# A change to a kernel

A Trainium2 kernel in raw Bass for eight cores. Each change is traced through the code before it is run; then its result is given, and at the end why.

## The inputs

The reference program's inputs, by name, type and shape, before any split over the cores:

~~~text
dense_ctx: float32 [512, 16]
ids: int32 [512, 39]
tbl_0: float32 [125000, 16]
tbl_1: float32 [1000, 16]
tbl_2: float32 [125000, 16]
tbl_3: float32 [125000, 16]
tbl_4: float32 [125000, 16]
tbl_5: float32 [125000, 16]
tbl_6: float32 [1250, 16]
tbl_7: float32 [1250, 16]
tbl_8: float32 [12500, 16]
tbl_9: float32 [1250, 16]
tbl_10: float32 [1000, 16]
tbl_11: float32 [12500, 16]
tbl_12: float32 [125000, 16]
tbl_13: float32 [125000, 16]
tbl_14: float32 [1000, 16]
tbl_15: float32 [1250, 16]
tbl_16: float32 [12500, 16]
tbl_17: float32 [1000, 16]
tbl_18: float32 [125000, 16]
tbl_19: float32 [12500, 16]
tbl_20: float32 [125000, 16]
tbl_21: float32 [125000, 16]
tbl_22: float32 [125000, 16]
tbl_23: float32 [125000, 16]
tbl_24: float32 [1000, 16]
tbl_25: float32 [125000, 16]
tbl_26: float32 [1000, 16]
tbl_27: float32 [12500, 16]
tbl_28: float32 [125000, 16]
tbl_29: float32 [12500, 16]
tbl_30: float32 [1250, 16]
tbl_31: float32 [1250, 16]
tbl_32: float32 [1000, 16]
tbl_33: float32 [1250, 16]
tbl_34: float32 [1250, 16]
tbl_35: float32 [12500, 16]
tbl_36: float32 [1250, 16]
tbl_37: float32 [12500, 16]
tbl_38: float32 [1250, 16]
W_top1: float32 [400, 512]
b_top1: float32 [512]
W_top2: float32 [512, 256]
b_top2: float32 [256]
W_top3: float32 [256, 1]
L0_rec_W0: float32 [128, 1521]
L0_rec_b0: float32 [128]
L0_rec_W1: float32 [128, 4992]
L0_rec_b1: float32 [128]
L0_rec_W2: float32 [128, 4992]
L0_rec_b2: float32 [128]
~~~

## The kernel

This version passes the check below. Parts that the changes do not touch are left out, as marked.

~~~python
from contextlib import ExitStack
import numpy as np
import concourse.bass as bass
from concourse import mybir
ALU = mybir.AluOpType
ACT = mybir.ActivationFunctionType
AX_X = mybir.AxisListType.X
F32 = mybir.dt.float32
F32R = mybir.dt.float32r
I32 = mybir.dt.int32
CORES = 8
P = 128
BANK = 512
BATCH, F, D = 512, 39, 16
H = 128
B = BATCH // CORES
TILE_B = P // D
TILES = B // TILE_B
SINGLES = 2
GATHERS = 3
GATHER_F = F // GATHERS
ROWS = TILE_B * GATHER_F
GROUP = P // F
GROUP_ROWS = GROUP * F
GROUPS = (TILES - SINGLES) // GROUP
GROUP_AT = SINGLES * GATHERS
NGATHER = GROUP_AT + GROUPS * TILE_B
UNITS = SINGLES + GROUPS
def unit_of(t):
    return t if t < SINGLES else SINGLES + (t - SINGLES) // GROUP
def tiles_of(u):
    first = u if u < SINGLES else SINGLES + (u - SINGLES) * GROUP
    return first, first + (1 if u < SINGLES else GROUP)
def gathers_of(u):
    first = u * GATHERS if u < SINGLES else GROUP_AT + (u - SINGLES) * TILE_B
    return first, first + (GATHERS if u < SINGLES else TILE_B)
NDELTA = (F + 1) // 2
PAIRS = NDELTA * F
CHUNK_DELTAS = P // F
PAIR_ROWS = CHUNK_DELTAS * F
PAIR_CHUNKS = -(-NDELTA // CHUNK_DELTAS)
PAD_PAIRS = PAIR_CHUNKS * PAIR_ROWS
QUAD_PARTS = [[(0, 2), (2, 4), (4, PAIR_CHUNKS)], [(0, 4), (4, PAIR_CHUNKS)]]
WRAPPED = F + NDELTA - 1
WRAPPED_ROWS = F + PAIR_CHUNKS * CHUNK_DELTAS - 1
JC = BANK // H
CHUNKS = -(-F // JC)
FIELDS = [list(range(c * JC, min(F, c * JC + JC))) for c in range(CHUNKS)]
VBANKS = 5
LAST_G2_BANK = (TILES * CHUNKS - VBANKS) % VBANKS
ACT_CHUNKS = [[1, 3, 5, 7, 9]] * (TILES - 1) + [[0, 2, 4, 6, 8]]
DVE_CHUNKS = [[c for c in range(CHUNKS) if c not in a] for a in ACT_CHUNKS]
NPROD = max(len(a) for a in ACT_CHUNKS)
G2_FIRST = 12
G2_FIELDS = [(0, G2_FIRST), (G2_FIRST, F + 1)]
FE = F + 1
K_TOP = 3
N1, N2 = 512, 256
M1, M2 = N1 // P, N2 // P
WIDE = 96
COL_B0, COL_B2, COL_BT1 = 0, 1, 2
COL_BT2 = COL_BT1 + M1
COL_WT3 = COL_BT2 + M2
NCOLS = COL_WT3 + M2
CONST_IDENT, CONST_TILE = 0, P
CONST_BSEL = CONST_TILE + TILE_B
CONST_JSEL = CONST_BSEL + TILE_B
CONST_FOLD = CONST_JSEL + GATHER_F
NCONST = CONST_FOLD + WIDE
X0_AT = PAIR_CHUNKS * P
SIDE_X1, SIDE_G2 = 0, P
TURN_AT = 0
FORM_AT = 4
Z1_AT = 5
PRODUCTS_AT = [0, 8] + [6] * (TILES - 2)
FINISH_AT = [0, 5, 5] + [4] * (TILES - 3)
G2_AT = 9
LAYER0_FROM = [2, 4] + [2] * (TILES - 2)
LAYER0_PARTS = [range(0, 3), range(3, 5), range(5, 7)]
SPREAD_IN = {2: 2, 4: 3}
W2_FROM = 1
W1_AHEAD = [2] * 4 + [4] * (CHUNKS - 4)
B1_AT = 4
WARM = [16, 4, 1, 0]
GATHER_STEPS = [0, 5, 5, TILE_B]
def w2_chunks(t):
    c = 2 * (t - W2_FROM)
    return (c, c + 1) if 0 <= c < CHUNKS else ()
def parts_done(t, n):
    return sum(len(QUAD_PARTS[u]) for u in range(t)) + n
def x0_done(u):
    return 2 * min(u, SINGLES) + max(u - SINGLES, 0) + 1
def dve_chunk(t, c):
    return c in DVE_CHUNKS[t]
def sums_done(t, c):
    before = sum(len(FIELDS[x]) for u in range(t) for x in DVE_CHUNKS[u])
    return before + sum(len(FIELDS[x]) for x in DVE_CHUNKS[t] if x <= c)
def muls_done(t, k):
    before = sum(len(FIELDS[x]) for u in range(t) for x in ACT_CHUNKS[u])
    return before + sum(len(FIELDS[x]) for x in ACT_CHUNKS[t][:k + 1])
def pool_chunks(t):
    return len(ACT_CHUNKS[t]) - (t == TILES - 1)
def partials_done(t, i):
    return sum(len(ACT_CHUNKS[u]) for u in range(t)) + i
def build_program():
    return bass.Bass("TRN2", target_bir_lowering=False)
def bass_dlrm(nc, table, index, consts, cols, w0, b1, w1, w2, dense, wt1_h, wt1_d, wt2_h, y):
    ctx = ExitStack()
    with ctx:
        def sb(name, shape, dt=F32):
            return ctx.enter_context(nc.sbuf_tensor(name, shape, dt))
        def sem(name):
            return ctx.enter_context(nc.semaphore(name))
        index_raw = sb("index_raw", [GROUP_ROWS, 2, NGATHER], I32)
        row_of = sb("row_of", [GROUP_ROWS, NGATHER], I32)
        const_sb = sb("const_sb", [P, NCONST])
        col_sb = sb("col_sb", [P, NCOLS])
        ident = const_sb[:, CONST_IDENT:CONST_IDENT + P]
        tile_mask = const_sb[:, CONST_TILE:CONST_TILE + TILE_B]
        sample_mask = const_sb[0:ROWS, CONST_BSEL:CONST_BSEL + TILE_B]
        parts_fold = const_sb[:, CONST_FOLD:CONST_FOLD + WIDE]
        field_select = const_sb[0:ROWS, CONST_JSEL:CONST_JSEL + GATHER_F]
        b1_row = sb("b1_row", [P, H])
        emb = sb("emb", [GROUP_ROWS, NGATHER, D])
# ... lines 125 to 130 left out
        x0_rows = nc.dram_tensor("x0_rows", (TILES - SINGLES, WRAPPED_ROWS, P), F32, kind="Internal").ap()
# ... lines 132 to 134 left out
        w_raw = sb("w_raw", [P, F * H])
        w1_hi = sb("w1_hi", [P, F * H], F32R)
        w1_lo = sb("w1_lo", [P, F * H], F32R)
        w2_parts = sb("w2_parts", [P, 2, F * H], F32R)
        x1_hi = sb("x1_hi", [P, TILES, P], F32R)
        x1_lo = sb("x1_lo", [P, TILES, P], F32R)
        acc = sb("acc", [P, 2, 2 * H])
        prod = sb("prod", [P, NPROD, JC * H])
        partial = sb("partial", [P, 2, JC * H])
        x2 = sb("x2", [P, 2, H])
        g2_parts = sb("g2_parts", [P, FE, 2, B], F32R)
        z2 = sb("z2", [P, WIDE])
        b0_x16 = sb("b0_x16", [P, 1])
        b2_x16 = sb("b2_x16", [P, 1])
        z1_raw = sb("z1_raw", [P, B])
        z1 = sb("z1", [P, WIDE])
        z3_parts = sb("z3_parts", [2 * B, 2 * H])
        z3 = sb("z3", [P, WIDE])
        dense_sb = sb("dense_sb", [D, WIDE])
        wt1 = sb("wt1", [P, K_TOP, N1])
# ... lines 155 to 159 left out
        v = ctx.enter_context(nc.psum_tensor("v", [P, VBANKS, BANK], F32))
        quad_ps = ctx.enter_context(nc.psum_tensor("quad_ps", [P, 2 * BANK], F32))
        side = ctx.enter_context(nc.psum_tensor("side", [P, BANK], F32))
        x0_ps = [v[:, VBANKS - 1, 0:F] if u == 1 else quad_ps[:, X0_AT:X0_AT + GROUP_ROWS] for u in range(UNITS)]
        def quad_part_ps(t, a, b):
            if t == 0 and a < QUAD_PARTS[0][0][1]:
                return v[0:PAIR_ROWS, 1, a * P:b * P]
            return quad_ps[0:PAIR_ROWS, a * P:b * P]
        idle_ps = v[:, 0, 0:P]
        x1_ps = [side[:, SIDE_X1:SIDE_X1 + P] if t < SINGLES else quad_ps[:, 0:P] for t in range(TILES)]
        g2_ps = [side[:, SIDE_G2:SIDE_G2 + TILE_B * FE]] * (TILES - 1) + [v[:, LAST_G2_BANK, 0:TILE_B * FE]]
        h1_ps = [quad_ps[:, (c // 2) * BANK + (c % 2) * WIDE:][:, 0:WIDE] for c in range(M1)]
        z3_parts_ps, z3_ps = v[:, (LAST_G2_BANK + 1) % VBANKS, 0:2 * H], side[:, 0:WIDE]
        h2_ps = [v[:, (LAST_G2_BANK + 2 + c) % VBANKS, 0:WIDE] for c in range(M2)]
        y_ps = v[0:1, (LAST_G2_BANK + 2 + M2) % VBANKS, 0:WIDE]
        s_index, s_const, s_cols, s_b1, s_w0 = (sem(n) for n in ("s_index", "s_const", "s_cols", "s_b1", "s_w0"))
        s_w1 = [sem(f"s_w1_{c}") for c in range(CHUNKS)]
        s_w2 = [sem(f"s_w2_{c}") for c in range(0, CHUNKS, 2)]
        s_top, s_out = sem("s_top"), sem("s_out")
        s_field = [[sem(f"s_field{u}_{n}") for n in range(GATHERS)] for u in range(SINGLES)]
        s_gathered = [sem(f"s_gathered{u}") for u in range(SINGLES, UNITS)]
# ... lines 181 to 184 left out
        s_zeros = sem("s_zeros")
        s_w0_sum = sem("s_w0_sum")
        s_w1_hi, s_w1_lo = sem("s_w1_hi"), sem("s_w1_lo")
        s_w2_hi = sem("s_w2_hi")
        s_w2_lo_pool, s_w2_lo_dve = sem("s_w2_lo_pool"), sem("s_w2_lo_dve")
        s_scaled = sem("s_scaled")
        s_emb_spread = sem("s_emb_spread")
        s_x0_ps = sem("s_x0_ps")
# ... lines 193 to 206 left out
        s_joined = sem("s_joined")
        s_x2 = sem("s_x2")
        s_g2_ps = sem("s_g2_ps")
        s_g2_hi, s_g2_lo = sem("s_g2_hi"), sem("s_g2_lo")
        s_g2_last_hi = sem("s_g2_last_hi")
        s_z2 = sem("s_z2")
        s_z1_full = sem("s_z1_full")
        s_z3_parts_ps, s_z3_parts = sem("s_z3_parts_ps"), sem("s_z3_parts")
        s_z3_ps, s_z3 = sem("s_z3_ps"), sem("s_z3")
        s_h1_ps, s_h2_ps, s_y_ps = sem("s_h1_ps"), sem("s_h2_ps"), sem("s_y_ps")
        s_h1_act, s_h1_dve, s_h2_act, s_h2_dve = (sem(n) for n in ("s_h1_act", "s_h1_dve", "s_h2_act", "s_h2_dve"))
        s_y = sem("s_y")
        def chunk_cols(c):
            return slice(FIELDS[c][0] * H, (FIELDS[c][-1] + 1) * H)
        block = ctx.enter_context(nc.Block())
        @block.sync
        def _(sp):
            sp.dma_start(index_raw[:, :, :], index).then_inc(s_index, 16)
            sp.dma_start(const_sb[:, :], consts).then_inc(s_const, 16)
            sp.dma_start(w0_raw[:, :, :], w0).then_inc(s_w0, 16)
            sp.dma_start(col_sb[:, :], cols).then_inc(s_cols, 16)
            for c in range(CHUNKS):
                if c >= W1_AHEAD[c]:
                    sp.wait_ge(s_w1[c - W1_AHEAD[c]], 16)
                if c == B1_AT:
                    sp.dma_start(b1_row[:, :], b1.broadcast_to([P, H])).then_inc(s_b1, 16)
                sp.dma_start(w_raw[:, chunk_cols(c)], w1[:, chunk_cols(c)]).then_inc(s_w1[c], 16)
            def lay_w2(c):
                a, b = FIELDS[c][0] * H, (FIELDS[c + 1][-1] + 1) * H
                sp.wait_ge(s_w1_lo, c + 2)
                sp.dma_start(w_raw[:, a:b], w2[:, a:b]).then_inc(s_w2[c // 2], 16)
            def lay_rows(t):
                u = unit_of(t)
                row = (t - tiles_of(u)[0]) * F
                g, h = gathers_of(u)
                sp.wait_ge(s_gathered[u - SINGLES], 16 * TILE_B)
                for at, n in ((0, F), (F, WRAPPED_ROWS - F)):
                    sp.dma_start(x0_rows[t - SINGLES, at:at + n, :].rearrange("j (g d) -> j g d", d=D),
                                 emb[row:row + n, g:h, :]).then_inc(s_x0_rows[t - SINGLES], 16)
            def lay_pairs(t):
                rows = x0_rows[t - SINGLES, :, :]
                sp.wait_ge(s_x0_rows[t - SINGLES], 32)
                if t - 2 >= SINGLES:
                    sp.wait_ge(s_quad_rows, t - 1 - SINGLES)
                else:
                    sp.wait_ge(s_w0_sum, 1)
                first = bass.AP(tensor=rows.tensor, offset=rows.offset, ap=[[0, CHUNK_DELTAS], [P, F], [1, P]])
                sp.dma_start(pair_first[:, t % 2, :], first).then_inc(s_pairs[t - SINGLES], 16)
                for e in range(CHUNK_DELTAS):
                    second = bass.AP(tensor=rows.tensor, offset=rows.offset + e * P,
                                     ap=[[P, F], [CHUNK_DELTAS * P, PAIR_CHUNKS], [1, P]])
                    sp.dma_start(pair_second[e * F:(e + 1) * F, t % 2, :].rearrange("j (c p) -> j c p", p=P),
                                 second).then_inc(s_pairs[t - SINGLES], 16)
            for t in range(SINGLES, TILES):
                first, end = tiles_of(unit_of(t))
                if t == first:
                    lay_rows(t)
                lay_pairs(t)
                if t == first:
                    for other in range(first + 1, end):
                        lay_rows(other)
                if 2 * (t - SINGLES) < CHUNKS:
                    lay_w2(2 * (t - SINGLES))
            sp.wait_ge(s_zeros, 1)
            sp.dma_start(dense_sb[:, 0:B], dense).then_inc(s_top, 16)
            sp.dma_start(wt1_dense[:, :], wt1_d).then_inc(s_top, 16)
            sp.dma_start(wt1[:, :, :], wt1_h).then_inc(s_top, 16)
            sp.dma_start(wt2[:, :, :], wt2_h).then_inc(s_top, 16)
            sp.wait_ge(s_y, 1)
            sp.dma_start(y, y_row[:, :]).then_inc(s_out, 16)
            sp.wait_ge(s_out, 16)
        @block.gpsimd
        def _(pool):
            def gather(u, first=0, end=None):
                a, b = gathers_of(u)
                rows = ROWS if u < SINGLES else GROUP_ROWS
                for g in range(a + first, b if end is None else a + end):
                    nc.gpsimd.indirect_dma_start(
                        emb[0:rows, g, :], None, table,
                        bass.IndirectOffsetOnAxis(row_of[0:rows, g:g + 1], 0)).then_inc(
                            s_field[u][g - a] if u < SINGLES else s_gathered[u - SINGLES], 16)
            def spread_x0(t):
                pool.wait_ge(s_x0, x0_done(t))
                pool.wait_ge(s_ready, 1)
                nc.gpsimd.tensor_tensor(
                    spread[:, t, :, 0:F], tile_mask.unsqueeze(2).broadcast_to([P, TILE_B, F]),
                    x0[:, t, 0:F].unsqueeze(1).broadcast_to([P, TILE_B, F]), ALU.mult).then_inc(s_spread, 1)
            def sum_products(t):
                into, last = partial[:, t % 2, :], pool_chunks(t) - 1
                for k in range(1, last + 1):
                    w = len(FIELDS[ACT_CHUNKS[t][k]]) * H
                    if k > 1:
                        pool.wait_ge(s_partial, partials_done(t, k - 1))
                    elif t >= 2:
                        pool.wait_ge(s_x2, t - 1)
                    pool.wait_ge(s_mul, muls_done(t, k))
                    out = prod[:, last, :] if t == TILES - 1 and k == last else into
                    nc.gpsimd.tensor_tensor(out[:, 0:w], prod[:, 0, 0:w] if k == 1 else into[:, 0:w],
                                            prod[:, k, 0:w], ALU.add).then_inc(s_partial, 1)
                if t < TILES - 1:
                    pool.wait_ge(s_partial, partials_done(t, last))
                    nc.gpsimd.tensor_tensor(into[:, 0:2 * H], into[:, 0:2 * H], into[:, 2 * H:4 * H],
                                            ALU.add).then_inc(s_partial, 1)
            def w2_low(c):
                pool.wait_ge(s_w2_hi, c + 1)
                nc.gpsimd.tensor_tensor(w2_parts[:, 1, chunk_cols(c)], w_raw[:, chunk_cols(c)],
                                        w2_parts[:, 0, chunk_cols(c)].bitcast(F32), ALU.subtract).then_inc(s_w2_lo_pool, 1)
            for one in (z1, z2, z3, dense_sb):
                nc.gpsimd.memset(one[:, B:WIDE], 0.0)
            for several in (h1, h2):
                ins = nc.gpsimd.memset(several[:, :, B:WIDE], 0.0)
            ins.then_inc(s_zeros, 1)
            pool.wait_ge(s_index, 16)
            nc.gpsimd.tensor_tensor(row_of[:, :], index_raw[:, 0, :], index_raw[:, 1, :], ALU.add).then_inc(s_row_of, 1)
            pool.wait_ge(s_row_of, 1)
            for u in range(UNITS - 1):
                gather(u)
            pool.wait_ge(s_const, 16)
            for t in range(TILES):
                if t < SINGLES:
                    spread_x0(t)
                if t < len(GATHER_STEPS) - 1:
                    gather(UNITS - 1, GATHER_STEPS[t], GATHER_STEPS[t + 1])
                if t > 0 and w2_chunks(t - 1):
                    w2_low(w2_chunks(t - 1)[0])
                sum_products(t)
        @block.scalar
        def _(act):
            def w1_high(c):
                act.wait_ge(s_w1[c], 16)
                nc.scalar.activation(w1_hi[:, chunk_cols(c)], w_raw[:, chunk_cols(c)], ACT.Copy).then_inc(s_w1_hi, 1)
            def copy_x0(u):
                a, b = tiles_of(u)
                formed = x0_ps[u][:, 0:(b - a) * F].rearrange("p (t j) -> p t j", j=F)
                act.wait_ge(s_x0_ps, u + 1)
                nc.scalar.activation(x0[:, a:b, 0:F], formed, ACT.Copy).then_inc(s_x0, 1)
                if u < SINGLES:
                    nc.scalar.activation(x0[:, a:b, F:WRAPPED], formed[:, :, 0:WRAPPED - F], ACT.Copy).then_inc(s_x0, 1)
            def spread_part(u, n):
                a, b = tiles_of(u)
                if n == 0:
                    act.wait_ge(s_ready, 1)
                    act.wait_ge(s_x0, x0_done(u))
                nc.scalar.activation(spread[:, a:b, n, 0:F], x0[:, a:b, 0:F], ACT.Copy,
                                     scale=tile_mask[:, n:n + 1]).then_inc(s_spread_group, 1)
            def copy_quad(t):
                for part, (a, b) in enumerate(QUAD_PARTS[t]):
                    act.wait_ge(s_quad_ps, parts_done(t, part + 1))
                    nc.scalar.activation(quad[:, t % 2, a * P:b * P], quad_part_ps(t, a, b), ACT.Copy).then_inc(s_quad, 1)
            def x1_high(t):
                if t == 0:
                    act.wait_ge(s_cols, 16)
                act.wait_ge(s_x1_ps, t + 1)
                nc.scalar.activation(x1_hi[:, t, :], x1_ps[t], ACT.Identity,
                                     bias=col_sb[:, COL_B0:COL_B0 + 1]).then_inc(s_x1_hi, 1)
            def products(t, c):
                k = ACT_CHUNKS[t].index(c)
                act.wait_ge(s_v, t * CHUNKS + c + 1)
                if t > 0:
                    act.wait_ge(s_partial, partials_done(t - 1, max(k, 1)))
                for x, j in enumerate(FIELDS[c]):
                    nc.scalar.activation(prod[:, k, x * H:(x + 1) * H],
                                         v[:, (t * CHUNKS + c) % VBANKS, x * H:(x + 1) * H],
                                         ACT.Copy, scale=x0[:, t, j:j + 1]).then_inc(s_mul, 1)
            def g2_high(t):
                act.wait_ge(s_g2_ps, t + 1)
                nc.scalar.activation(g2_parts[:, :, 0, t * TILE_B:(t + 1) * TILE_B],
                                     g2_ps[t].rearrange("p (b j) -> p j b", b=TILE_B), ACT.Copy).then_inc(s_g2_hi, 1)
            def w2_high(c):
                act.wait_ge(s_w2[c // 2], 16)
                nc.scalar.activation(w2_parts[:, 0, chunk_cols(c)], w_raw[:, chunk_cols(c)], ACT.Copy).then_inc(s_w2_hi, 1)
            for c in range(2):
                w1_high(c)
            copy_x0(0)
# ... lines 381 to 388 left out
            nc.scalar.mul(b0_x16[:, :], col_sb[:, COL_B0:COL_B0 + 1], float(D)).then_inc(s_scaled, 1)
            nc.scalar.mul(b2_x16[:, :], col_sb[:, COL_B2:COL_B2 + 1], float(D)).then_inc(s_scaled, 1)
            for t in range(TILES):
                for c in range(CHUNKS):
# ... lines 393 to 399 left out
                        x1_high(t + 1)
                    if not dve_chunk(t, c):
                        products(t, c)
                    if c == 8:
                        for e in w2_chunks(t):
                            w2_high(e)
                    if (t, c) == (TILES - 1, Z1_AT):
                        act.wait_ge(s_z1, TILES)
                        act.wait_ge(s_scaled, 2)
                        nc.scalar.activation(z1[:, 0:B], z1_raw[:, :], ACT.Identity,
                                             bias=b0_x16[:, 0:1]).then_inc(s_z1_full, 1)
                if t > 0:
                    g2_high(t - 1)
            act.wait_ge(s_z3_parts_ps, 1)
            nc.scalar.activation(z3_parts[:, :], z3_parts_ps, ACT.Copy).then_inc(s_z3_parts, 1)
            act.wait_ge(s_z3_ps, 1)
            nc.scalar.activation(z3[:, 0:B], z3_ps[:, 0:B], ACT.Identity, bias=b2_x16[:, 0:1]).then_inc(s_z3, 1)
            act.wait_ge(s_h1_ps, 1)
            for c in range(M1 // 2):
                nc.scalar.activation(h1[:, c, 0:B], h1_ps[c][:, 0:B], ACT.Relu,
                                     bias=col_sb[:, COL_BT1 + c:COL_BT1 + c + 1]).then_inc(s_h1_act, 1)
            act.wait_ge(s_h2_ps, 1)
            nc.scalar.activation(h2[:, 0, 0:B], h2_ps[0][:, 0:B], ACT.Relu, bias=col_sb[:, COL_BT2:COL_BT2 + 1]).then_inc(s_h2_act, 1)
            act.wait_ge(s_y_ps, 1)
            nc.scalar.activation(y_row[:, :], y_ps[:, 0:B], ACT.Copy).then_inc(s_y, 1)
        @block.vector
        def _(dve):
            def w1_low(c):
                dve.wait_ge(s_w1_hi, c + 1)
                nc.vector.tensor_tensor(w1_lo[:, chunk_cols(c)], w_raw[:, chunk_cols(c)], w1_hi[:, chunk_cols(c)].bitcast(F32),
                                        ALU.subtract).then_inc(s_w1_lo, 1)
            def spread_emb(t):
                if t == 0:
                    dve.wait_ge(s_const, 16)
                for n in range(GATHERS):
                    dve.wait_ge(s_field[t][n], 16)
                    nc.vector.tensor_tensor(
                        emb_spread[:, t, n, :, :],
                        emb[0:ROWS, t * GATHERS + n, :].unsqueeze(1).broadcast_to([ROWS, TILE_B, D]),
                        sample_mask.unsqueeze(2).broadcast_to([ROWS, TILE_B, D]), ALU.mult).then_inc(s_emb_spread, 1)
# ... lines 440 to 448 left out
            def row_products(t):
                dve.wait_ge(s_pairs[t - SINGLES], 16 * (1 + CHUNK_DELTAS))
                dve.wait_ge(s_x1_ps, t - 1)
                nc.vector.tensor_tensor(
                    quad[:, t % 2, :].rearrange("q (c p) -> q c p", p=P),
                    pair_second[:, t % 2, :].rearrange("q (c p) -> q c p", p=P),
                    pair_first[:, t % 2, :].unsqueeze(1).broadcast_to([PAIR_ROWS, PAIR_CHUNKS, P]),
                    ALU.mult).then_inc(s_quad_rows, 1)
            def x1_low(t):
                dve.wait_ge(s_x1_hi, t + 1)
                nc.vector.scalar_tensor_tensor(out=x1_lo[:, t, :], in0=x1_ps[t], scalar=col_sb[:, COL_B0:COL_B0 + 1],
                                               in1=x1_hi[:, t, :].bitcast(F32), op0=ALU.add,
                                               op1=ALU.subtract).then_inc(s_x1_lo, 1)
                nc.vector.tensor_reduce(z1_raw[:, t * TILE_B:(t + 1) * TILE_B],
                                        x1_ps[t].rearrange("p (b d) -> p b d", d=D), AX_X, ALU.add).then_inc(s_z1, 1)
            def g2_low(t):
                dve.wait_ge(s_g2_hi, t + 1)
                high = g2_parts[:, :, 0, t * TILE_B:(t + 1) * TILE_B]
                nc.vector.tensor_tensor(g2_parts[:, :, 1, t * TILE_B:(t + 1) * TILE_B],
                                        g2_ps[t].rearrange("p (b j) -> p j b", b=TILE_B), high.bitcast(F32),
                                        ALU.subtract).then_inc(s_g2_lo, 1)
            def w2_low(c):
                dve.wait_ge(s_w2_hi, c + 1)
                nc.vector.tensor_tensor(w2_parts[:, 1, chunk_cols(c)], w_raw[:, chunk_cols(c)],
                                        w2_parts[:, 0, chunk_cols(c)].bitcast(F32), ALU.subtract).then_inc(s_w2_lo_dve, 1)
            def sums(t, c):
                done = sums_done(t, c) - len(FIELDS[c])
                k = done - sums_done(t, -1)
                dve.wait_ge(s_v, t * CHUNKS + c + 1)
                if t == 0 and k == 0:
                    dve.wait_ge(s_b1, 16)
                if k == 0 and t >= 2:
                    dve.wait_ge(s_x2, t - 1)
                for x, j in enumerate(FIELDS[c]):
                    into = acc[:, t % 2, (k % 2) * H:(k % 2) * H + H]
                    term = v[:, (t * CHUNKS + c) % VBANKS, x * H:(x + 1) * H]
                    weight = x0[:, t, j:j + 1]
                    if k >= 2:
                        dve.wait_ge(s_sum, done - 1)
                    if k == 1:
                        nc.vector.tensor_scalar(into, term, weight, None, ALU.mult).then_inc(s_sum, 1)
                    else:
                        nc.vector.scalar_tensor_tensor(out=into, in0=term, scalar=weight,
                                                       in1=b1_row[:, :] if k == 0 else into,
                                                       op0=ALU.mult, op1=ALU.add).then_inc(s_sum, 1)
                    k += 1
                    done += 1
            def finish_x2(t):
                dve.wait_ge(s_sum, sums_done(t, CHUNKS))
                dve.wait_ge(s_partial, partials_done(t + 1, 0))
                nc.vector.tensor_tensor(acc[:, t % 2, :], acc[:, t % 2, :], partial[:, t % 2, 0:2 * H],
                                        ALU.add).then_inc(s_joined, 1)
                dve.wait_ge(s_joined, t + 1)
                if t >= 2:
                    dve.wait_ge(s_g2_ps, t - 1)
                nc.vector.tensor_tensor(x2[:, t % 2, :], acc[:, t % 2, 0:H], acc[:, t % 2, H:2 * H],
                                        ALU.add).then_inc(s_x2, 1)
# ... lines 506 to 508 left out
            nc.vector.tensor_copy(spread[:, :, :, F], tile_mask.unsqueeze(1).broadcast_to([P, TILES, TILE_B])).then_inc(s_ready, 1)
            dve.wait_ge(s_w0, 16)
            nc.vector.tensor_tensor(w0_sum[:, :], w0_raw[:, 0, :], w0_raw[:, 1, :], ALU.add).then_inc(s_w0_sum, 1)
            w1_low(0)
            spread_emb(0)
# ... lines 514 to 522 left out
            for t in range(TILES):
                for c in range(CHUNKS):
                    if dve_chunk(t, c):
                        sums(t, c)
                    if (t, c) == (1, 0):
                        row_products(2)
                    if c == 1 and t > 1:
                        g2_low(t - 2)
                        if w2_chunks(t - 1):
                            w2_low(w2_chunks(t - 1)[1])
                    if c == FINISH_AT[t] and t > 0:
                        finish_x2(t - 1)
                    if c == LAYER0_FROM[t] + len(LAYER0_PARTS) and t + 1 < TILES:
# ... lines 536 to 539 left out
            last = pool_chunks(t) - 1
            dve.wait_ge(s_partial, partials_done(t, last))
            dve.wait_ge(s_mul, muls_done(t, last + 1))
            dve.wait_ge(s_g2_ps, t - 1)
            nc.vector.tensor_reduce(x2[:, t % 2, :], prod[:, last:last + 2, :].rearrange("p k (x h) -> p h (k x)", x=JC),
                                    AX_X, ALU.add).then_inc(s_x2, 1)
            g2_low(TILES - 2)
            dve.wait_ge(s_g2_ps, TILES)
            for n, (a, b) in enumerate(G2_FIELDS):
                whole = g2_ps[t].rearrange("p (b j) -> p j b", b=TILE_B)[:, a:b, :]
                high, low = (g2_parts[:, a:b, e, t * TILE_B:(t + 1) * TILE_B] for e in range(2))
                nc.vector.tensor_copy(high, whole).then_inc(s_g2_last_hi, 1)
                dve.wait_ge(s_g2_last_hi, n + 1)
                nc.vector.tensor_tensor(low, whole, high.bitcast(F32), ALU.subtract).then_inc(s_g2_lo, 1)
            dve.wait_ge(s_g2_hi, TILES - 1)
            dve.wait_ge(s_g2_lo, TILES + 1)
            nc.vector.tensor_tensor(z2[:, 0:B], g2_parts[:, F, 0, :].bitcast(F32), g2_parts[:, F, 1, :].bitcast(F32),
                                    ALU.add).then_inc(s_z2, 1)
            dve.wait_ge(s_h1_ps, 2)
            for c in range(M1 // 2, M1):
                nc.vector.tensor_scalar(h1[:, c, 0:B], h1_ps[c][:, 0:B], col_sb[:, COL_BT1 + c:COL_BT1 + c + 1], 0.0,
                                        ALU.add, ALU.max).then_inc(s_h1_dve, 1)
            dve.wait_ge(s_h2_ps, 2)
            nc.vector.tensor_scalar(h2[:, 1, 0:B], h2_ps[1][:, 0:B], col_sb[:, COL_BT2 + 1:COL_BT2 + 2], 0.0,
                                    ALU.add, ALU.max).then_inc(s_h2_dve, 1)
        @block.tensor
        def _(pe):
            def form_x0(u):
                a, b = tiles_of(u)
                if u >= SINGLES:
                    pe.wait_ge(s_quad, parts_done(SINGLES, 0))
                    pe.wait_ge(s_x0, x0_done(u) - 1)
                if u < SINGLES:
                    for n in range(GATHERS):
                        pe.wait_ge(s_emb_spread, u * GATHERS + n + 1)
                        ins = nc.tensor.matmul(x0_ps[u][:, n * GATHER_F:(n + 1) * GATHER_F],
                                               emb_spread[:, u, n, :, :].rearrange("r b d -> r (b d)"), field_select,
                                               start=True, stop=True)
                else:
                    g, h = gathers_of(u)
                    pe.wait_ge(s_gathered[u - SINGLES], 16 * TILE_B)
                    ins = nc.tensor.transpose(x0_ps[u], emb[:, g:h, :].rearrange("r g d -> r (g d)"),
                                              ident[0:GROUP_ROWS, 0:GROUP_ROWS])
                ins.then_inc(s_x0_ps, 1)
# ... lines 584 to 593 left out
            def layer0(t, chunks):
                if t == 0:
                    pe.wait_ge(s_w0_sum, 1)
                elif chunks[0] == 0:
                    if t == SINGLES:
                        pe.wait_ge(s_quad, parts_done(SINGLES, 0))
                    else:
                        pe.wait_ge(s_z1, t)
                for c in chunks:
                    if t < SINGLES:
                        pe.wait_ge(s_quad, parts_done(t, [c < b for a, b in QUAD_PARTS[t]].index(True) + 1))
                    else:
                        pe.wait_ge(s_quad_rows, t - SINGLES + 1)
                    ins = nc.tensor.matmul(x1_ps[t], w0_sum[:, c * H:(c + 1) * H], quad[:, t % 2, c * P:(c + 1) * P],
                                           start=(c == 0), stop=(c == PAIR_CHUNKS - 1))
                if chunks[-1] == PAIR_CHUNKS - 1:
                    ins.then_inc(s_x1_ps, 1)
            def layer1(t, c):
# ... lines 612 to 627 left out
                if c == 0:
                    pe.wait_ge(s_x1_lo, t + 1)
                nc.tensor.matmul(out, x1_lo[:, t, :], w1_hi[:, chunk_cols(c)], start=False, stop=True).then_inc(s_v, 1)
            def form_g2(t, terms=()):
                if t < SINGLES:
                    pe.wait_ge(s_spread, t + 1)
                else:
                    pe.wait_ge(s_spread_group, TILE_B * (unit_of(t) - SINGLES + 1))
                if t == 0:
                    pe.wait_ge(s_z1, SINGLES)
                elif t < TILES - 1:
                    pe.wait_ge(s_g2_lo, t)
                over = spread[:, t, :, :].rearrange("p b j -> p (b j)")
                for n, (term, added) in enumerate(terms):
                    pe.wait_ge(s_sum, added)
                    nc.tensor.matmul(g2_ps[t], term, over, start=(n == 0), stop=False)
                pe.wait_ge(s_x2, t + 1)
                nc.tensor.matmul(g2_ps[t], x2[:, t % 2, :], over, start=not terms, stop=True).then_inc(s_g2_ps, 1)
            def keep_warm(n):
                for _ in range(n):
                    nc.tensor.matmul(idle_ps, ident, ident, start=True, stop=True)
            pe.wait_ge(s_const, 16)
# ... lines 650 to 657 left out
            for t in range(TILES):
                for c in range(CHUNKS):
# ... lines 660 to 663 left out
                        layer0(t + 1, LAYER0_PARTS[c - LAYER0_FROM[t]])
                    if c == FORM_AT and t + 2 < TILES and tiles_of(unit_of(t + 2))[0] == t + 2:
                        form_x0(unit_of(t + 2))
                    if c == G2_AT and t > 0:
                        form_g2(t - 1)
            def add_z2(chunks):
                for c in chunks:
                    nc.tensor.matmul(h1_ps[c], wt1[:, 1, c * P:(c + 1) * P], z2[:, :], start=False, stop=False,
                                     skip_group_check=True)
            pe.wait_ge(s_zeros, 1)
            pe.wait_ge(s_z1_full, 1)
            pe.wait_ge(s_top, 64)
            for c in range(M1):
                nc.tensor.matmul(h1_ps[c], wt1[:, 0, c * P:(c + 1) * P], z1[:, :], start=(c % 2 == 0), stop=False,
                                 skip_group_check=True)
            t, added = TILES - 1, sums_done(TILES - 1, CHUNKS)
            halves = [(added - sums_done(t, -1)) % 2, (added - sums_done(t, -1) + 1) % 2]
            form_g2(t, terms=[(acc[:, t % 2, h * H:(h + 1) * H], added - 1 + n) for n, h in enumerate(halves)])
            for c in range(M1):
                nc.tensor.matmul(h1_ps[c], wt1_dense[:, c * P:(c + 1) * P], dense_sb[:, :], start=False, stop=False,
                                 skip_group_check=True)
            pe.wait_ge(s_mul, muls_done(TILES - 1, CHUNKS))
            pe.wait_ge(s_w2_lo_pool, CHUNKS // 2)
            pe.wait_ge(s_w2_lo_dve, CHUNKS // 2)
            for j in range(F):
                if j in (0, G2_FIRST):
                    pe.wait_ge(s_g2_lo, TILES + (j > 0))
                ins = nc.tensor.matmul(z3_parts_ps, g2_parts[:, j, :, :].rearrange("k e b -> k (e b)"),
                                       w2_parts[:, :, j * H:(j + 1) * H], start=(j == 0), stop=(j == F - 1))
            ins.then_inc(s_z3_parts_ps, 1)
            pe.wait_ge(s_z2, 1)
            add_z2(range(M1 // 2))
            pe.wait_ge(s_z3_parts, 1)
            for part in range(2):
                ins = nc.tensor.matmul(z3_ps, z3_parts[:, part * H:(part + 1) * H], parts_fold, start=(part == 0),
                                       stop=(part == 1))
            ins.then_inc(s_z3_ps, 1)
            add_z2(range(M1 // 2, M1))
            pe.wait_ge(s_z3, 1)
            for c in range(M1):
                ins = nc.tensor.matmul(h1_ps[c], wt1[:, 2, c * P:(c + 1) * P], z3[:, :], start=False, stop=True,
                                       skip_group_check=True)
                if c % 2 == 1:
                    ins.then_inc(s_h1_ps, 1)
            for c in range(M2):
                for k in range(M1):
# ... lines 710 to 713 left out
                    ins = nc.tensor.matmul(h2_ps[c], wt2[:, k, c * P:(c + 1) * P], h1[:, k, :], start=(k == 0),
                                           stop=(k == M1 - 1))
                ins.then_inc(s_h2_ps, 1)
            for k in range(M2):
                pe.wait_ge(s_h2_dve if k else s_h2_act, 1)
                ins = nc.tensor.matmul(y_ps, col_sb[:, COL_WT3 + k:COL_WT3 + k + 1], h2[:, k, :], start=(k == 0),
                                       stop=(k == M2 - 1))
            ins.then_inc(s_y_ps, 1)
def constants():
    out = np.zeros((P, NCONST), np.float32)
    out[:, CONST_IDENT:CONST_IDENT + P] = np.eye(P, dtype=np.float32)
    for p in range(P):
        out[p, CONST_TILE + p // D] = 1.0
        out[p, CONST_FOLD + p % B] = 1.0
    for r in range(ROWS):
        out[r, CONST_BSEL + r // GATHER_F] = 1.0
        out[r, CONST_JSEL + r % GATHER_F] = 1.0
    return out
def gather_layout(fields):
    out = np.zeros((GROUP_ROWS, NGATHER), fields.dtype)
    singles = fields[:SINGLES * TILE_B].reshape(SINGLES, TILE_B, GATHERS, GATHER_F)
    out[:ROWS, :GROUP_AT] = singles.transpose(1, 3, 0, 2).reshape(ROWS, GROUP_AT)
    groups = fields[SINGLES * TILE_B:].reshape(GROUPS, GROUP, TILE_B, F)
    out[:, GROUP_AT:] = groups.transpose(1, 3, 0, 2).reshape(GROUP_ROWS, GROUPS * TILE_B)
    return out
def pair_layout(w):
    rows = np.zeros((PAD_PAIRS, H), np.float32)
    for q in range(PAIRS):
        delta, j = divmod(q, F)
        rows[q] = w[:, j, (j + delta) % F]
    return rows.reshape(PAIR_CHUNKS, PAIR_ROWS, H).transpose(1, 0, 2).reshape(PAIR_ROWS, PAIR_CHUNKS * H)
def columns(a):
    return np.asarray(a).reshape(-1, P).T
def kernel(**inputs):
# ... lines 748 to 750 left out
    def given(name, each):
        each = [np.ascontiguousarray(a) for a in each]
        for c in range(CORES):
            maps[c][f"in_{name}_dram"] = each[c % len(each)]
        return nc.dram_tensor(f"in_{name}_dram", each[0].shape, mybir.dt.from_np(each[0].dtype), kind="ExternalInput").ap()
# ... lines 756 to 767 left out
    w2 = np.asarray(inputs["L0_rec_W2"]).reshape(H, F, H).transpose(2, 1, 0).reshape(H, F * H)
# ... lines 769 to 772 left out
    y = nc.dram_tensor("out_y_dram", (1, B), F32, kind="ExternalOutput").ap()
# ... lines 774 to 782 left out
~~~

## The check

Each version is built for the chip and then run in the instruction-level simulator with its race detector on. The run must end, and the outputs must be finite and agree with the reference within bounds. A version can fail by a data race, a semaphore race, a deadlock, NaN or inf, wrong values, a read of memory that it has not written, or a refusal by the build. The simulator fills memory that was never written with NaN and refuses most reads of bytes that still belong to an earlier tile.

## Change 1, to the kernel above

~~~diff
--- before.py
+++ after.py
@@ -58,6 +58,10 @@
 N1, N2 = 512, 256
 M1, M2 = N1 // P, N2 // P
 WIDE = 96
+QUARTER = 32
+QUARTERS = P // QUARTER
+HALF_B = QUARTER
+HALF_T = HALF_B // TILE_B
 COL_B0, COL_B2, COL_BT1 = 0, 1, 2
 COL_BT2 = COL_BT1 + M1
 COL_WT3 = COL_BT2 + M2
@@ -66,7 +70,7 @@
 CONST_BSEL = CONST_TILE + TILE_B
 CONST_JSEL = CONST_BSEL + TILE_B
 CONST_FOLD = CONST_JSEL + GATHER_F
-NCONST = CONST_FOLD + WIDE
+NCONST = CONST_FOLD + HALF_B
 X0_AT = PAIR_CHUNKS * P
 SIDE_X1, SIDE_G2 = 0, P
 TURN_AT = 0
@@ -78,14 +82,12 @@
 LAYER0_FROM = [2, 4] + [2] * (TILES - 2)
 LAYER0_PARTS = [range(0, 3), range(3, 5), range(5, 7)]
 SPREAD_IN = {2: 2, 4: 3}
-W2_FROM = 1
+Z3_TILE = 6
+Z3_STEPS = [0, 4, 8, 12, 16, 20, 24, 28, 32, 36, F]
 W1_AHEAD = [2] * 4 + [4] * (CHUNKS - 4)
 B1_AT = 4
 WARM = [16, 4, 1, 0]
 GATHER_STEPS = [0, 5, 5, TILE_B]
-def w2_chunks(t):
-    c = 2 * (t - W2_FROM)
-    return (c, c + 1) if 0 <= c < CHUNKS else ()
 def parts_done(t, n):
     return sum(len(QUAD_PARTS[u]) for u in range(t)) + n
 def x0_done(u):
@@ -118,7 +120,7 @@
         ident = const_sb[:, CONST_IDENT:CONST_IDENT + P]
         tile_mask = const_sb[:, CONST_TILE:CONST_TILE + TILE_B]
         sample_mask = const_sb[0:ROWS, CONST_BSEL:CONST_BSEL + TILE_B]
-        parts_fold = const_sb[:, CONST_FOLD:CONST_FOLD + WIDE]
+        parts_fold = const_sb[:, CONST_FOLD:CONST_FOLD + HALF_B]
         field_select = const_sb[0:ROWS, CONST_JSEL:CONST_JSEL + GATHER_F]
         b1_row = sb("b1_row", [P, H])
         emb = sb("emb", [GROUP_ROWS, NGATHER, D])
@@ -135,20 +137,21 @@
         w_raw = sb("w_raw", [P, F * H])
         w1_hi = sb("w1_hi", [P, F * H], F32R)
         w1_lo = sb("w1_lo", [P, F * H], F32R)
-        w2_parts = sb("w2_parts", [P, 2, F * H], F32R)
+        w2_sb = sb("w2_sb", [P, F * H])
         x1_hi = sb("x1_hi", [P, TILES, P], F32R)
         x1_lo = sb("x1_lo", [P, TILES, P], F32R)
         acc = sb("acc", [P, 2, 2 * H])
         prod = sb("prod", [P, NPROD, JC * H])
         partial = sb("partial", [P, 2, JC * H])
         x2 = sb("x2", [P, 2, H])
-        g2_parts = sb("g2_parts", [P, FE, 2, B], F32R)
-        z2 = sb("z2", [P, WIDE])
+        g2_flat = sb("g2_flat", [P, F * B + WIDE])
+        g2_sb = g2_flat[:, 0:FE * B].rearrange("p (j b) -> p j b", b=B)
+        z2 = g2_flat[:, F * B:F * B + WIDE]
         b0_x16 = sb("b0_x16", [P, 1])
         b2_x16 = sb("b2_x16", [P, 1])
         z1_raw = sb("z1_raw", [P, B])
         z1 = sb("z1", [P, WIDE])
-        z3_parts = sb("z3_parts", [2 * B, 2 * H])
+        z3_parts = sb("z3_parts", [P, 2, H])
         z3 = sb("z3", [P, WIDE])
         dense_sb = sb("dense_sb", [D, WIDE])
         wt1 = sb("wt1", [P, K_TOP, N1])
@@ -169,12 +172,13 @@
         x1_ps = [side[:, SIDE_X1:SIDE_X1 + P] if t < SINGLES else quad_ps[:, 0:P] for t in range(TILES)]
         g2_ps = [side[:, SIDE_G2:SIDE_G2 + TILE_B * FE]] * (TILES - 1) + [v[:, LAST_G2_BANK, 0:TILE_B * FE]]
         h1_ps = [quad_ps[:, (c // 2) * BANK + (c % 2) * WIDE:][:, 0:WIDE] for c in range(M1)]
-        z3_parts_ps, z3_ps = v[:, (LAST_G2_BANK + 1) % VBANKS, 0:2 * H], side[:, 0:WIDE]
+        z3_parts_ps = [quad_ps[:, BANK:BANK + H], v[:, (LAST_G2_BANK + 1) % VBANKS, 0:H]]
+        z3_ps = [quad_ps[:, BANK + H:BANK + H + HALF_B], side[:, 0:HALF_B]]
         h2_ps = [v[:, (LAST_G2_BANK + 2 + c) % VBANKS, 0:WIDE] for c in range(M2)]
         y_ps = v[0:1, (LAST_G2_BANK + 2 + M2) % VBANKS, 0:WIDE]
         s_index, s_const, s_cols, s_b1, s_w0 = (sem(n) for n in ("s_index", "s_const", "s_cols", "s_b1", "s_w0"))
         s_w1 = [sem(f"s_w1_{c}") for c in range(CHUNKS)]
-        s_w2 = [sem(f"s_w2_{c}") for c in range(0, CHUNKS, 2)]
+        s_w2 = sem("s_w2")
         s_top, s_out = sem("s_top"), sem("s_out")
         s_field = [[sem(f"s_field{u}_{n}") for n in range(GATHERS)] for u in range(SINGLES)]
         s_gathered = [sem(f"s_gathered{u}") for u in range(SINGLES, UNITS)]
@@ -185,8 +189,6 @@
         s_zeros = sem("s_zeros")
         s_w0_sum = sem("s_w0_sum")
         s_w1_hi, s_w1_lo = sem("s_w1_hi"), sem("s_w1_lo")
-        s_w2_hi = sem("s_w2_hi")
-        s_w2_lo_pool, s_w2_lo_dve = sem("s_w2_lo_pool"), sem("s_w2_lo_dve")
         s_scaled = sem("s_scaled")
         s_emb_spread = sem("s_emb_spread")
         s_x0_ps = sem("s_x0_ps")
@@ -207,9 +209,8 @@
         s_joined = sem("s_joined")
         s_x2 = sem("s_x2")
         s_g2_ps = sem("s_g2_ps")
-        s_g2_hi, s_g2_lo = sem("s_g2_hi"), sem("s_g2_lo")
-        s_g2_last_hi = sem("s_g2_last_hi")
-        s_z2 = sem("s_z2")
+        s_g2 = sem("s_g2")
+        s_g2_last = sem("s_g2_last")
         s_z1_full = sem("s_z1_full")
         s_z3_parts_ps, s_z3_parts = sem("s_z3_parts_ps"), sem("s_z3_parts")
         s_z3_ps, s_z3 = sem("s_z3_ps"), sem("s_z3")
@@ -233,8 +234,7 @@
                 sp.dma_start(w_raw[:, chunk_cols(c)], w1[:, chunk_cols(c)]).then_inc(s_w1[c], 16)
             def lay_w2(c):
                 a, b = FIELDS[c][0] * H, (FIELDS[c + 1][-1] + 1) * H
-                sp.wait_ge(s_w1_lo, c + 2)
-                sp.dma_start(w_raw[:, a:b], w2[:, a:b]).then_inc(s_w2[c // 2], 16)
+                sp.dma_start(w2_sb[:, a:b], w2[:, a:b]).then_inc(s_w2, 16)
             def lay_rows(t):
                 u = unit_of(t)
                 row = (t - tiles_of(u)[0]) * F
@@ -307,10 +307,6 @@
                     pool.wait_ge(s_partial, partials_done(t, last))
                     nc.gpsimd.tensor_tensor(into[:, 0:2 * H], into[:, 0:2 * H], into[:, 2 * H:4 * H],
                                             ALU.add).then_inc(s_partial, 1)
-            def w2_low(c):
-                pool.wait_ge(s_w2_hi, c + 1)
-                nc.gpsimd.tensor_tensor(w2_parts[:, 1, chunk_cols(c)], w_raw[:, chunk_cols(c)],
-                                        w2_parts[:, 0, chunk_cols(c)].bitcast(F32), ALU.subtract).then_inc(s_w2_lo_pool, 1)
             for one in (z1, z2, z3, dense_sb):
                 nc.gpsimd.memset(one[:, B:WIDE], 0.0)
             for several in (h1, h2):
@@ -327,8 +323,6 @@
                     spread_x0(t)
                 if t < len(GATHER_STEPS) - 1:
                     gather(UNITS - 1, GATHER_STEPS[t], GATHER_STEPS[t + 1])
-                if t > 0 and w2_chunks(t - 1):
-                    w2_low(w2_chunks(t - 1)[0])
                 sum_products(t)
         @block.scalar
         def _(act):
@@ -368,13 +362,17 @@
                     nc.scalar.activation(prod[:, k, x * H:(x + 1) * H],
                                          v[:, (t * CHUNKS + c) % VBANKS, x * H:(x + 1) * H],
                                          ACT.Copy, scale=x0[:, t, j:j + 1]).then_inc(s_mul, 1)
-            def g2_high(t):
+            def g2_out(t):
                 act.wait_ge(s_g2_ps, t + 1)
-                nc.scalar.activation(g2_parts[:, :, 0, t * TILE_B:(t + 1) * TILE_B],
-                                     g2_ps[t].rearrange("p (b j) -> p j b", b=TILE_B), ACT.Copy).then_inc(s_g2_hi, 1)
-            def w2_high(c):
-                act.wait_ge(s_w2[c // 2], 16)
-                nc.scalar.activation(w2_parts[:, 0, chunk_cols(c)], w_raw[:, chunk_cols(c)], ACT.Copy).then_inc(s_w2_hi, 1)
+                nc.scalar.activation(g2_sb[:, :, t * TILE_B:(t + 1) * TILE_B],
+                                     g2_ps[t].rearrange("p (b j) -> p j b", b=TILE_B), ACT.Copy).then_inc(s_g2, 1)
+            def z3_out(half):
+                act.wait_ge(s_z3_parts_ps, half + 1)
+                nc.scalar.activation(z3_parts[:, half, :], z3_parts_ps[half], ACT.Copy).then_inc(s_z3_parts, 1)
+            def z3_full(half):
+                act.wait_ge(s_z3_ps, half + 1)
+                nc.scalar.activation(z3[:, half * HALF_B:(half + 1) * HALF_B], z3_ps[half], ACT.Identity,
+                                     bias=b2_x16[:, 0:1]).then_inc(s_z3, 1)
             for c in range(2):
                 w1_high(c)
             copy_x0(0)
@@ -400,20 +398,19 @@
                         x1_high(t + 1)
                     if not dve_chunk(t, c):
                         products(t, c)
-                    if c == 8:
-                        for e in w2_chunks(t):
-                            w2_high(e)
+                    if (t, c) == (Z3_TILE + 1, 1):
+                        z3_out(0)
+                    if (t, c) == (Z3_TILE + 1, 7):
+                        z3_full(0)
                     if (t, c) == (TILES - 1, Z1_AT):
                         act.wait_ge(s_z1, TILES)
                         act.wait_ge(s_scaled, 2)
                         nc.scalar.activation(z1[:, 0:B], z1_raw[:, :], ACT.Identity,
                                              bias=b0_x16[:, 0:1]).then_inc(s_z1_full, 1)
                 if t > 0:
-                    g2_high(t - 1)
-            act.wait_ge(s_z3_parts_ps, 1)
-            nc.scalar.activation(z3_parts[:, :], z3_parts_ps, ACT.Copy).then_inc(s_z3_parts, 1)
-            act.wait_ge(s_z3_ps, 1)
-            nc.scalar.activation(z3[:, 0:B], z3_ps[:, 0:B], ACT.Identity, bias=b2_x16[:, 0:1]).then_inc(s_z3, 1)
+                    g2_out(t - 1)
+            z3_out(1)
+            z3_full(1)
             act.wait_ge(s_h1_ps, 1)
             for c in range(M1 // 2):
                 nc.scalar.activation(h1[:, c, 0:B], h1_ps[c][:, 0:B], ACT.Relu,
@@ -461,16 +458,6 @@
                                                op1=ALU.subtract).then_inc(s_x1_lo, 1)
                 nc.vector.tensor_reduce(z1_raw[:, t * TILE_B:(t + 1) * TILE_B],
                                         x1_ps[t].rearrange("p (b d) -> p b d", d=D), AX_X, ALU.add).then_inc(s_z1, 1)
-            def g2_low(t):
-                dve.wait_ge(s_g2_hi, t + 1)
-                high = g2_parts[:, :, 0, t * TILE_B:(t + 1) * TILE_B]
-                nc.vector.tensor_tensor(g2_parts[:, :, 1, t * TILE_B:(t + 1) * TILE_B],
-                                        g2_ps[t].rearrange("p (b j) -> p j b", b=TILE_B), high.bitcast(F32),
-                                        ALU.subtract).then_inc(s_g2_lo, 1)
-            def w2_low(c):
-                dve.wait_ge(s_w2_hi, c + 1)
-                nc.vector.tensor_tensor(w2_parts[:, 1, chunk_cols(c)], w_raw[:, chunk_cols(c)],
-                                        w2_parts[:, 0, chunk_cols(c)].bitcast(F32), ALU.subtract).then_inc(s_w2_lo_dve, 1)
             def sums(t, c):
                 done = sums_done(t, c) - len(FIELDS[c])
                 k = done - sums_done(t, -1)
@@ -526,10 +513,6 @@
                         sums(t, c)
                     if (t, c) == (1, 0):
                         row_products(2)
-                    if c == 1 and t > 1:
-                        g2_low(t - 2)
-                        if w2_chunks(t - 1):
-                            w2_low(w2_chunks(t - 1)[1])
                     if c == FINISH_AT[t] and t > 0:
                         finish_x2(t - 1)
                     if c == LAYER0_FROM[t] + len(LAYER0_PARTS) and t + 1 < TILES:
@@ -543,18 +526,10 @@
             dve.wait_ge(s_g2_ps, t - 1)
             nc.vector.tensor_reduce(x2[:, t % 2, :], prod[:, last:last + 2, :].rearrange("p k (x h) -> p h (k x)", x=JC),
                                     AX_X, ALU.add).then_inc(s_x2, 1)
-            g2_low(TILES - 2)
             dve.wait_ge(s_g2_ps, TILES)
             for n, (a, b) in enumerate(G2_FIELDS):
-                whole = g2_ps[t].rearrange("p (b j) -> p j b", b=TILE_B)[:, a:b, :]
-                high, low = (g2_parts[:, a:b, e, t * TILE_B:(t + 1) * TILE_B] for e in range(2))
-                nc.vector.tensor_copy(high, whole).then_inc(s_g2_last_hi, 1)
-                dve.wait_ge(s_g2_last_hi, n + 1)
-                nc.vector.tensor_tensor(low, whole, high.bitcast(F32), ALU.subtract).then_inc(s_g2_lo, 1)
-            dve.wait_ge(s_g2_hi, TILES - 1)
-            dve.wait_ge(s_g2_lo, TILES + 1)
-            nc.vector.tensor_tensor(z2[:, 0:B], g2_parts[:, F, 0, :].bitcast(F32), g2_parts[:, F, 1, :].bitcast(F32),
-                                    ALU.add).then_inc(s_z2, 1)
+                nc.vector.tensor_copy(g2_sb[:, a:b, t * TILE_B:(t + 1) * TILE_B],
+                                      g2_ps[t].rearrange("p (b j) -> p j b", b=TILE_B)[:, a:b, :]).then_inc(s_g2_last, 1)
             dve.wait_ge(s_h1_ps, 2)
             for c in range(M1 // 2, M1):
                 nc.vector.tensor_scalar(h1[:, c, 0:B], h1_ps[c][:, 0:B], col_sb[:, COL_BT1 + c:COL_BT1 + c + 1], 0.0,
@@ -636,13 +611,24 @@
                 if t == 0:
                     pe.wait_ge(s_z1, SINGLES)
                 elif t < TILES - 1:
-                    pe.wait_ge(s_g2_lo, t)
+                    pe.wait_ge(s_g2, t)
                 over = spread[:, t, :, :].rearrange("p b j -> p (b j)")
                 for n, (term, added) in enumerate(terms):
                     pe.wait_ge(s_sum, added)
                     nc.tensor.matmul(g2_ps[t], term, over, start=(n == 0), stop=False)
                 pe.wait_ge(s_x2, t + 1)
                 nc.tensor.matmul(g2_ps[t], x2[:, t % 2, :], over, start=not terms, stop=True).then_inc(s_g2_ps, 1)
+            def z3_terms(half, fields):
+                for j in fields:
+                    q = j % QUARTERS
+                    ins = nc.tensor.matmul(z3_parts_ps[half][q * QUARTER:(q + 1) * QUARTER, :],
+                                           g2_sb[:, j, half * HALF_B:(half + 1) * HALF_B], w2_sb[:, j * H:(j + 1) * H],
+                                           start=(j < QUARTERS), stop=(j >= F - QUARTERS))
+                if fields[-1] == F - 1:
+                    ins.then_inc(s_z3_parts_ps, 1)
+            def fold_z3(half):
+                pe.wait_ge(s_z3_parts, half + 1)
+                nc.tensor.matmul(z3_ps[half], z3_parts[:, half, :], parts_fold, start=True, stop=True).then_inc(s_z3_ps, 1)
             def keep_warm(n):
                 for _ in range(n):
                     nc.tensor.matmul(idle_ps, ident, ident, start=True, stop=True)
@@ -664,6 +650,13 @@
                         layer0(t + 1, LAYER0_PARTS[c - LAYER0_FROM[t]])
                     if c == FORM_AT and t + 2 < TILES and tiles_of(unit_of(t + 2))[0] == t + 2:
                         form_x0(unit_of(t + 2))
+                    if t == Z3_TILE:
+                        if c == 0:
+                            pe.wait_ge(s_w2, 16 * (CHUNKS // 2))
+                            pe.wait_ge(s_g2, HALF_T)
+                        z3_terms(0, range(Z3_STEPS[c], Z3_STEPS[c + 1]))
+                    if (t, c) == (Z3_TILE + 1, 5):
+                        fold_z3(0)
                     if c == G2_AT and t > 0:
                         form_g2(t - 1)
             def add_z2(chunks):
@@ -683,23 +676,14 @@
                 nc.tensor.matmul(h1_ps[c], wt1_dense[:, c * P:(c + 1) * P], dense_sb[:, :], start=False, stop=False,
                                  skip_group_check=True)
             pe.wait_ge(s_mul, muls_done(TILES - 1, CHUNKS))
-            pe.wait_ge(s_w2_lo_pool, CHUNKS // 2)
-            pe.wait_ge(s_w2_lo_dve, CHUNKS // 2)
-            for j in range(F):
-                if j in (0, G2_FIRST):
-                    pe.wait_ge(s_g2_lo, TILES + (j > 0))
-                ins = nc.tensor.matmul(z3_parts_ps, g2_parts[:, j, :, :].rearrange("k e b -> k (e b)"),
-                                       w2_parts[:, :, j * H:(j + 1) * H], start=(j == 0), stop=(j == F - 1))
-            ins.then_inc(s_z3_parts_ps, 1)
-            pe.wait_ge(s_z2, 1)
+            pe.wait_ge(s_g2, TILES - 1)
+            for n, (a, b) in enumerate(G2_FIELDS):
+                pe.wait_ge(s_g2_last, n + 1)
+                z3_terms(1, range(a, min(b, F)))
             add_z2(range(M1 // 2))
-            pe.wait_ge(s_z3_parts, 1)
-            for part in range(2):
-                ins = nc.tensor.matmul(z3_ps, z3_parts[:, part * H:(part + 1) * H], parts_fold, start=(part == 0),
-                                       stop=(part == 1))
-            ins.then_inc(s_z3_ps, 1)
+            fold_z3(1)
             add_z2(range(M1 // 2, M1))
-            pe.wait_ge(s_z3, 1)
+            pe.wait_ge(s_z3, 2)
             for c in range(M1):
                 ins = nc.tensor.matmul(h1_ps[c], wt1[:, 2, c * P:(c + 1) * P], z3[:, :], start=False, stop=True,
                                        skip_group_check=True)
@@ -724,7 +708,7 @@
     out[:, CONST_IDENT:CONST_IDENT + P] = np.eye(P, dtype=np.float32)
     for p in range(P):
         out[p, CONST_TILE + p // D] = 1.0
-        out[p, CONST_FOLD + p % B] = 1.0
+        out[p, CONST_FOLD + p % HALF_B] = 1.0
     for r in range(ROWS):
         out[r, CONST_BSEL + r // GATHER_F] = 1.0
         out[r, CONST_JSEL + r % GATHER_F] = 1.0
~~~

### Trace

1. The diff, hunk by hunk.
- Constants: `QUARTER`=32, `QUARTERS`=4, `HALF_B`=32, `HALF_T`=4. `NCONST` shrinks; `Z3_TILE`=6 and `Z3_STEPS` are new; `w2_chunks` goes.
- SBUF: `w2_parts` becomes `w2_sb`, `g2_parts` becomes `g2_flat` with views `g2_sb` and `z2`, and `z3_parts` is reshaped.
- PSUM: `z3_parts_ps` and `z3_ps` become pairs; half 0 lies in the second bank of `quad_ps`.
- Semaphores: one `s_w2`; `s_g2` and `s_g2_last` replace the high/low ones; `s_z2` goes.
- SP: `lay_w2` targets `w2_sb` without a wait. Pool: `w2_low` goes.
- ACT: `g2_out`, `z3_out`, `z3_full`; half 0 at tile 7, chunks 1 and 7.
- DVE: low parts and the `z2` sum go; the last tile is copied directly.
- PE: `z3_terms`, `fold_z3`; half 0 during tile 6, fold at (7, 5). The tail uses half 1.
- `constants`: fold modulo 32.

2. Sizes. TILES=8, CHUNKS=10, PAIR_CHUNKS=7, GROUP=3, units 0, 1, {2,3,4}, {5,6,7}. Per partition `w2_sb` takes 19968 bytes against 39936 before, and `g2_flat` takes 2592*4=10368 against 20480. `z3_parts` stays at 1024 bytes and the separate `z2` goes. Space falls.

3. Does `s_w2` reach 16*5=80? `if 2 * (t - SINGLES) < CHUNKS` holds for t=2..6, with c=0,2,4,6,8: five DMAs of 16. The PE waits only for 80, the full total, so no partial count can mislead it. The five column ranges cover fields 0..38. The last DMA stands after `lay_pairs(6)`, which waits for `s_quad_rows` 3. PE's own `layer0(6)` during tile 5 already needs `s_quad_rows` 5, so SP has the means to get past it. `w2_sb` has no other writer, so the dropped `s_w1_lo` wait protected only `w_raw`.

4. Who writes `g2_sb` and `z2` before they are read? `g2_out(t)` writes all 40 fields for columns t*8..t*8+7, t=0..6; DVE writes tile 7 in fields [0,12) and [12,40). Half 0 reads columns 0..31, tiles 0..3, after `s_g2` ≥ 4. Half 1 waits for `s_g2` 7, then `s_g2_last` 1 for j=0..11 and 2 for j=12..38. `z2` is `g2_flat[:, 2496:2592]`: its first 64 columns are field 39, and Pool's memset covers the other 32. `add_z2` follows those waits and `s_zeros`. The removed `s_z2` is replaced.

5. Are the four open groups in one bank safe? `z3_terms` writes partitions 32q..32q+31 with q=j%4. `start` is true for j=0..3, one per quadrant; `stop` for j=35 (q=3), 36 (0), 37 (1), 38 (2). The Trainium skill's PSUM page says `first_mm` clears the bank only over the quadrants written, and groups in different quadrants are independent. Operands are fp32 [128,32] and [128,128], output [32,128] at 0/32/64/96: legal column tiles with the same row span. `Z3_STEPS` covers 0..38 over c=0..9, and c=9 runs 36,37,38, so the increment comes once.

6. The fold: `z3_parts[:, half, :]` is [128,128], `parts_fold` is [128,32] with ones at p%32. It sums the four quadrants into 32 samples, matching `z3_ps[half]` of width 32. ACT fills both halves of `z3`, and PE waits for `s_z3` 2.

7. Can the new waits lock up? PE at (6,0) needs `s_g2` 4: ACT's `g2_out(3)` ends its tile 4, fed by `form_g2(3)` at PE (4,9). ACT at (7,1) needs the half-0 terms from PE (6,9). PE at (7,5) needs that copy, which ACT can issue after `products(7, 0)`. ACT at (7,7) then needs the fold. `form_g2(6)` needs `s_g2` 6, from the end of ACT tile 6. No cycle shows in these printed lines; layer1 is partly left out.

8. Half 1's memory. `LAST_G2_BANK`=(80-5)%5=0, so `z3_parts_ps[1]` is v bank 1. Its earlier chunk 76 is (7,6), an ACT chunk, and `s_mul` for all of tile 7 is waited for first. `z3_ps[1]` is in `side`, whose last `g2_out(6)` read is behind `s_g2` 7. These close.

9. Half 0's memory: `quad_ps` columns 512..639 for the parts and 640..671 for the fold. Earlier, x0 used 896..1012, last formed for unit 3 at PE (3,4). Tiles from 2 on put x1 in columns 0..127, the other bank. Later, `h1_ps[2]` is 512..607 and `h1_ps[3]` is 608..703, the same bank. What keeps the h1 writes behind ACT's reads of half 0?

10. The first h1 loop is preceded by `pe.wait_ge(s_zeros, 1)`, `pe.wait_ge(s_z1_full, 1)` and `pe.wait_ge(s_top, 64)`. `s_z1_full` is raised by ACT at `(TILES - 1, Z1_AT)`, that is (7,5). `z3_out(0)` is at (7,1), earlier in the ScalarE queue, which the skill describes as strict FIFO, so the parts read is before it. `z3_full(0)` is at (7,7), after it. Its read of columns 640..671 is therefore not covered by `s_z1_full`.

11. Could another PE wait cover it? Between `fold_z3(0)` at (7,5) and the h1 loop stand chunks 6..9 and `form_g2(6)`. With five v banks, reuse by chunk 9 concerns chunk 4, which ACT finishes at (7,4). `form_g2(6)` waits for `s_g2` 6 (end of ACT tile 6), the spread, and `s_x2` 7. That x2 comes from DVE's `finish_x2(6)` at (7,4), fed by tile 6 partials. `s_top` counts DMAs only. `s_mul` at `muls_done(TILES - 1, CHUNKS)` would reach ACT's (7,8), but it stands after the h1 loop and the dense loop. `s_z3` is waited for later still.

12. So after (7,5) ACT has four activations of `products(7, 6)` before `z3_full(0)`. Meanwhile PE may issue h1 c=2, with `start=True` in that bank, and c=3, whose columns 608..703 overwrite 640..671. An ACT read and a PE write meet in one bank and the same quadrants with no edge between them. The skill says such an access pair is a collision with wrong data; in the other order ACT could read h1 values as z3.

13. The accesses of steps 3 to 8 close with their waits. The fault is the unordered `z3_full(0)` read against h1 chunks 2 and 3. The missing edge does not depend on schedule, while wrong values would need a particular timing. The lines left out of layer1 would have to wait beyond bank reuse to close it. The forecast is a data race reported on `quad_ps`' second bank.

Verdict before the run: it fails with a data race (chance of passing: 8 in 100).

### Result

The version failed with a data race.

~~~text
PsumBankConflict: PSUM bank conflict (core 0): PE WRITE(quad_ps) and the earlier Activation READ(quad_ps) both use PSUM bank 6, partitions 0-31, and nothing orders them: the earlier instruction is Activation instruction #205 and engine PE is only synchronized with Activation instructions through #200.
Prior Instruction I-624 : ACT Activation out=[dt.float32@z3_set:[[96, 128], [1, 32]]] in=[dt.float32@quad_ps_set+640:[[1024, 128], [1, 32]], dt.float32@b2_x16_set:[[1, 128], [1, 1]], 1, 0] func=ActivationFunctionType.Identity  update:S[s_z3]++1
Current Instruction I-1738 :  PE Matmult out=[dt.float32@quad_ps_set+512:[[1024, 128], [1, 96]]] in=[dt.float32@z1_set:[[96, 128], [1, 96]], dt.float32@wt1_set+256:[[1536, 128], [1, 128]]] start_tensor_calc=True stop_tensor_calc=False tile_size=(128, 128) tile_position=(0, 0) 
~~~

## Trying a fix

Steps 10 to 12 found it: Activation #205 is `z3_full(0)`, reading `quad_ps+640` in bank 6. PE, synchronized only through #200, writes `h1_ps[2]` at +512. A repair needs a PE wait for `s_z3` 1 before the `h1` loop; that count comes from the read itself.

~~~diff
--- before.py
+++ after.py
@@ -666,4 +666,5 @@
             pe.wait_ge(s_zeros, 1)
             pe.wait_ge(s_z1_full, 1)
+            pe.wait_ge(s_z3, 1)
             pe.wait_ge(s_top, 64)
             for c in range(M1):
~~~

The wait puts `h1_ps[2]` and `h1_ps[3]` behind the read. It should not lock up: `fold_z3(0)` and all chunks of tile 7 are issued before it, so ScalarE can reach (7,7). The second `s_z3` increment needs `fold_z3(1)`, which PE issues after the wait, so the count is not ambiguous. What remains is a fault hidden later in the tail, such as a bank reuse or a wrong value; steps 4 to 8 make that unlikely. Chance of passing: 93 in 100.

The patched version passed the check.

The patched version passed, so the order on bank 6 holds and the added wait does not lock up; it was not run on a chip. The patch cures the fault, but also holds `h1_ps[0]` and `h1_ps[1]`, which lie in the other bank: a wait before `c == 2` would order the pair without holding those two. "A repair needs a PE wait" is too strong: raising `s_z1_full` after `z3_full(0)` would also order the pair.

## Why change 1 failed

Two engines on one PSUM bank and quadrant must be ordered, even at disjoint columns. The rule is in the Trainium skill's PSUM page, which says that the chip does not arbitrate: an overlap gives an error and wrong data. Before the change both `z3_ps` and `z3_parts_ps` lay outside `quad_ps`, so the h1 loop had no ScalarE read of either to wait for in its banks.

The trace in hindsight. The forecast was right. Steps 9 to 12 decided it, and they hold: the shared bank, an increment raised before the read, and no other printed wait in between. The four activations of step 12 agree with the distance between the message's two instruction numbers.

Steps 7 and 13 lean on `layer1`, partly left out; the message settles that no unseen wait there orders this pair. The failing run did not settle the lock-up question of step 7, but the patched version keeps those waits and ran to the end.

To carry over. When a change moves an intermediate result into a PSUM bank and quadrant that a later matmul group reuses, find the last read of that result by another engine and check that the group's waits cover the increment on that read, or one on a later compute instruction or drain of that engine; disjoint columns in the bank do not help.
